# A change to a kernel

A Trainium2 kernel in Tile. Each change is traced through the code before it is run; then its result is given, and at the end why.

## The kernel

This version passes the check below.

~~~python
import math
from contextlib import ExitStack
import concourse.bass as bass
import concourse.tile as tile
from concourse import mybir
from concourse.masks import make_identity
from concourse._compat import with_exitstack
FP = mybir.dt.float32
I32 = mybir.dt.int32
AF = mybir.ActivationFunctionType
ALU = mybir.AluOpType
AX = mybir.AxisListType
P = 128
EPS = 1e-5
BIG = 3.0e38
FILL0 = -1.0e9
FILL = -9.0e15
ALPHA = 0.2
@with_exitstack
def tile_adj_preln_d4(
    ctx: ExitStack,
    tc: tile.TileContext,
    x: bass.AP,
    adj: bass.AP,
    wq: bass.AP,
    wk: bass.AP,
    wv: bass.AP,
    wo: bass.AP,
    bo: bass.AP,
    w1: bass.AP,
    a1: bass.AP,
    ggw: bass.AP,
    w_ih: bass.AP,
    w_hh: bass.AP,
    b_ih: bass.AP,
    b_hh: bass.AP,
    w3: bass.AP,
    b3: bass.AP,
    a3: bass.AP,
    out: bass.AP,
):
    nc = tc.nc
    B, N, D = x.shape
    NL = ggw.shape[0]
    H0, H3 = 8, a3.shape[0]
    D0, C3 = D // H0, D // H3
    assert N == 2 * P and D == 2 * P and B % 2 == 0 and H0 == 8 and H3 == 4
    T = 4
    N2 = 2 * N
    SCALE = 1.0 / math.sqrt(D0)
    const = ctx.enter_context(tc.tile_pool(name="const", bufs=1))
    io = ctx.enter_context(tc.tile_pool(name="io", bufs=4))
    psum = ctx.enter_context(tc.tile_pool(name="psum", bufs=4, space=bass.MemoryType.PSUM))
    def bank2(name):
        return psum.tile([P, 2, 512], FP, tag="ps", name=name)
    def flat(ap):
        return ap.rearrange("p a b -> p (a b)")
    mm = nc.tensor.matmul
    def loads(p):
        xt = io.tile([P, T, D], FP, tag="x", name=f"x_{p}")
        at = io.tile([P, T, N], I32, tag="adj", name=f"adj_{p}")
        nc.sync.dma_start(xt, x[2 * p : 2 * p + 2].rearrange("g (c p) d -> p (g c) d", p=P))
        nc.sync.dma_start(at, adj[2 * p : 2 * p + 2].rearrange("g (c p) d -> p (g c) d", p=P))
        return xt, at
    loaded = {0: loads(0)}
    ident = const.tile([P, P], FP, name="ident")
    make_identity(nc, ident)
    mhalf = const.tile([P, T], FP, name="mhalf")
    nc.vector.memset(mhalf, -0.5)
    def load_w(name, w):
        t = const.tile([P, w.shape[0] // P, w.shape[1]], FP, name=name)
        nc.sync.dma_start(t, w.rearrange("(k p) o -> p k o", p=P))
        return t
    wq_sb = load_w("wq_sb", wq)
    wk_sb = load_w("wk_sb", wk)
    wv_sb = load_w("wv_sb", wv)
    wo_sb = load_w("wo_sb", wo)
    gg_sb = const.tile([P, NL, 2, D], FP, name="gg_sb")
    for l in range(NL):
        nc.sync.dma_start(gg_sb[:, l], ggw[l].rearrange("(k p) o -> p k o", p=P))
    def row_bcast(dst, vec):
        n = vec.shape[0]
        nc.sync.dma_start(
            dst, bass.AP(tensor=vec.tensor, offset=vec.offset, ap=[[0, P], [1, n]])
        )
    bo_bc = const.tile([P, D], FP, name="bo_bc")
    row_bcast(bo_bc, bo)
    w1a = const.tile([P, 2, D + 1], FP, name="w1a")
    nc.sync.dma_start(w1a[:, :, 0:D], w1.rearrange("(k p) o -> p k o", p=P))
    wa1_bc = const.tile([P, 2, P], FP, name="wa1_bc")
    w3a = const.tile([P, 2, D + H3], FP, name="w3a")
    wdst_bc = const.tile([P, 2, H3, P], FP, name="wdst_bc")
    b3a_bc = const.tile([P, D + H3], FP, name="b3a_bc")
    row_bcast(b3a_bc[:, 0:D], b3)
    wihT = const.tile([P, 2, 3 * D], FP, name="wihT")
    whhT = const.tile([P, 2, 3 * D], FP, name="whhT")
    brz = const.tile([P, 4], FP, name="brz")
    bih_sb = const.tile([P, 6], FP, name="bih_sb")
    bhh_sb = const.tile([P, 6], FP, name="bhh_sb")
    nc.sync.dma_start(bih_sb, b_ih.rearrange("(k p) -> p k", p=P))
    nc.sync.dma_start(bhh_sb, b_hh.rearrange("(k p) -> p k", p=P))
    with tc.tile_pool(name="prep", bufs=1) as prep:
        def transposed(dst, src, rows):
            n = rows // P
            for k in range(2):
                for o in range(0, n, 4):
                    m = min(4, n - o)
                    ps = bank2(f"tw_{k}_{o}")
                    for i in range(m):
                        nc.tensor.transpose(
                            ps[:, 0, i * P : (i + 1) * P],
                            src[:, o + i, k * P : (k + 1) * P],
                            ident,
                        )
                    nc.vector.tensor_copy(dst[:, k, o * P : (o + m) * P], ps[:, 0, 0 : m * P])
        for w, wT, nm in ((w_ih, wihT, "wih_sb"), (w_hh, whhT, "whh_sb")):
            t = prep.tile([P, 6, D], FP, tag="wg", bufs=2, name=nm)
            nc.sync.dma_start(t, w.rearrange("(k p) d -> p k d", p=P))
            transposed(wT, t, 3 * D)
        nc.vector.tensor_add(brz, bih_sb[:, 0:4], bhh_sb[:, 0:4])
        nc.vector.tensor_scalar_mul(brz, brz, 0.5)
        w1T = prep.tile([P, 2, D], FP, name="w1T")
        transposed(w1T, w1a, D)
        a1_sb = prep.tile([P, 2, 2], FP, name="a1_sb")
        nc.sync.dma_start(a1_sb.rearrange("p w k -> p (w k)"), a1.rearrange("(c p) e -> p (c e)", p=P))
        for f in range(2):
            ps = bank2(f"wa_{f}")
            for k in range(2):
                mm(ps[:, 0, 0:2], w1T[:, k, f * P : (f + 1) * P], a1_sb[:, :, k], start=k == 0, stop=k == 1)
            wa = prep.tile([P, 2], FP, tag="wa", bufs=2, name=f"wa_sb_{f}")
            nc.vector.tensor_copy(wa, ps[:, 0, 0:2])
            nc.vector.tensor_copy(wa1_bc[:, f, :], wa[:, 0:1].to_broadcast([P, P]))
            nc.vector.tensor_copy(w1a[:, f, D : D + 1], wa[:, 1:2])
        w3_sb = prep.tile([P, 2, D], FP, name="w3_sb")
        nc.sync.dma_start(w3_sb, w3.rearrange("(k p) o -> p k o", p=P))
        transposed(w3a, w3_sb, D)
        blk = prep.tile([P, 2, 2, H3], FP, name="blk")
        nc.vector.memset(blk, 0.0)
        for h in range(H3):
            r0 = (h * C3) % P
            for w in range(2):
                nc.sync.dma_start(
                    blk[r0 : r0 + C3, h * C3 // P, w, h : h + 1],
                    a3[h : h + 1, w * C3 : (w + 1) * C3].rearrange("o c -> c o"),
                )
        for f in range(2):
            ps = bank2(f"w3s_{f}")
            for k in range(2):
                mm(
                    ps[:, 0, 0 : 2 * H3],
                    w3_sb[:, k, f * P : (f + 1) * P],
                    blk[:, k].rearrange("p w h -> p (w h)"),
                    start=k == 0,
                    stop=k == 1,
                )
            nc.vector.tensor_copy(w3a[:, f, D : D + H3], ps[:, 0, 0:H3])
            ws = prep.tile([P, H3], FP, tag="ws", bufs=2, name=f"ws_{f}")
            nc.vector.tensor_copy(ws, ps[:, 0, H3 : 2 * H3])
            nc.vector.tensor_copy(wdst_bc[:, f], ws.unsqueeze(2).to_broadcast([P, H3, P]))
        b3_sb = prep.tile([P, 2], FP, name="b3_sb")
        nc.sync.dma_start(b3_sb, b3.rearrange("(k p) -> p k", p=P))
        b3_w = prep.tile([P, 2, P], FP, name="b3_w")
        nc.vector.tensor_copy(b3_w, b3_sb.unsqueeze(2).to_broadcast([P, 2, P]))
        blk_s = prep.tile([P, 2, H3], FP, name="blk_s")
        nc.vector.tensor_add(blk_s, blk[:, :, 0, :], blk[:, :, 1, :])
        ps = bank2("b3s")
        for k in range(2):
            mm(ps[:, 0, 0:H3], b3_w[:, k, :], blk_s[:, k, :], start=k == 0, stop=k == 1)
        nc.vector.tensor_copy(b3a_bc[:, D : D + H3], ps[:, 0, 0:H3])
    work = ctx.enter_context(tc.tile_pool(name="work", bufs=2))
    small = ctx.enter_context(tc.tile_pool(name="small", bufs=4))
    def w4(name):
        return work.tile([P, T, D], FP, tag="w4", bufs=17, name=name)
    def w4T(name):
        return w4(name).rearrange("p (a b) d -> p a (b d)", a=2)
    def w8(name):
        return work.tile([P, H0, N], FP, tag="w8", bufs=4, name=name)
    def mask(name):
        return work.tile([P, T, N], FP, tag="mask", bufs=2, name=name)
    def norm_relu_T(xt, nm):
        st = small.tile([P, T, 6], FP, tag="st", name=f"st_{nm}")
        mv = small.tile([P, T, 2], FP, tag="mv", name=f"mv_{nm}")
        for t in range(T):
            nc.vector.bn_stats(st[:, t, :], xt[:, t, :])
        for t in range(T):
            nc.vector.bn_aggr(mv[:, t, :], st[:, t, :])
        rs = small.tile([P, T], FP, tag="rs", name=f"rs_{nm}")
        nc.gpsimd.tensor_scalar_add(rs, mv[:, :, 1], EPS)
        nc.gpsimd.tensor_tensor(rs, rs, mhalf, ALU.pow)
        xn = w4(f"xn_{nm}")
        for t in range(T):
            nc.vector.tensor_scalar(
                xn[:, t, :], xt[:, t, :], mv[:, t, 0:1], rs[:, t : t + 1], ALU.subtract, ALU.mult
            )
        yield
        ps = bank2(f"psn_{nm}")
        for k in range(2):
            for t in range(T):
                nc.tensor.transpose(ps[:, k, t * P : (t + 1) * P], xn[:, t, k * P : (k + 1) * P], ident)
        hT = work.tile([P, 2, N2], FP, tag="hT", bufs=4, name=f"hT_{nm}")
        nc.scalar.activation(hT, ps, AF.Relu)
        return hT
    def token_mm(rhs, hT, ps4):
        for t in range(T):
            for k in range(2):
                mm(ps4[t], hT[:, k, t * P : (t + 1) * P], rhs[:, k, :], start=k == 0, stop=k == 1)
    def token_ps(name):
        ps = bank2(name)
        v = ps.rearrange("p a (b d) -> p (a b) d", d=D)
        return v, [v[:, t, :] for t in range(T)]
    def exp_rows(e, n, zs, nm):
        mx = small.tile([P, n], FP, tag=f"mx{n}", name=f"mx_{nm}")
        nc.vector.tensor_reduce(mx, e, AX.X, ALU.max, negate=True)
        for i in range(n):
            nc.scalar.activation(
                e[:, i, :], e[:, i, :], AF.Exp, bias=mx[:, i : i + 1], accum_out=zs[:, i : i + 1]
            )
    def layer0(xt, at, p):
        mb0 = mask(f"mb0_{p}")
        nc.vector.tensor_scalar(mb0, at, 0.0, BIG, ALU.is_gt, ALU.mult)
        nc.gpsimd.tensor_scalar_add(mb0, mb0, FILL0)
        hT = yield from norm_relu_T(xt, f"0_{p}")
        nc.gpsimd.tensor_add(xt, xt, bo_bc.unsqueeze(1).to_broadcast([P, T, D]))
        yield
        qk = []
        for w, nm in ((wq_sb, "q"), (wk_sb, "k")):
            ps = bank2(f"ps{nm}_{p}")
            for o in range(2):
                for k in range(2):
                    mm(ps[:, o, :], w[:, k, o * P : (o + 1) * P], hT[:, k, :], start=k == 0, stop=k == 1)
            t = w4T(f"{nm}T_{p}")
            nc.scalar.copy(t, ps)
            qk.append(t)
        qT, kT = qk
        psv, psv4 = token_ps(f"psv_{p}")
        token_mm(wv_sb, hT, psv4)
        v = w4(f"v_{p}")
        nc.vector.tensor_copy(v, psv)
        yield
        ctxs = w4(f"ctxs_{p}")
        def scores(t):
            g = t // 2
            s = w8(f"s_{p}_{t}")
            for half in range(2):
                ps = bank2(f"pss_{p}_{t}_{half}")
                for cc in range(2):
                    for j in range(2):
                        r = (2 * half + j) * D0
                        mm(
                            ps[:, j, cc * N : (cc + 1) * N],
                            qT[r : r + D0, cc, t * P : (t + 1) * P],
                            kT[r : r + D0, cc, g * N : (g + 1) * N],
                            start=True,
                            stop=True,
                        )
                nc.vector.scalar_tensor_tensor(
                    s[:, 4 * half : 4 * half + 4, :],
                    ps.rearrange("p a (b d) -> p (a b) d", d=N),
                    SCALE,
                    mb0[:, t : t + 1, :].to_broadcast([P, 4, N]),
                    ALU.mult,
                    ALU.min,
                )
            zs = small.tile([P, H0], FP, tag="zs8", name=f"zs0_{p}_{t}")
            exp_rows(s, H0, zs, f"0_{p}_{t}")
            return s, zs
        def attend(t, s, zs):
            g = t // 2
            pT = w8(f"pT_{p}_{t}").rearrange("p h (c d) -> p h c d", c=2)
            for half in range(2):
                ps = bank2(f"pst_{p}_{t}_{half}")
                psr = ps.rearrange("p a (b d) -> p (a b) d", d=P)
                for i in range(4):
                    for c in range(2):
                        nc.tensor.transpose(
                            psr[:, 2 * i + c, :], s[:, 4 * half + i, c * P : (c + 1) * P], ident
                        )
                dst = pT[:, 4 * half : 4 * half + 4].rearrange("p h c d -> p (h c d)")
                if half:
                    nc.scalar.copy(dst, flat(ps))
                else:
                    nc.vector.tensor_copy(dst, flat(ps))
            rz = small.tile([P, H0], FP, tag="rz8", name=f"rz0_{p}_{t}")
            nc.vector.reciprocal(rz, zs)
            ps = bank2(f"psc_{p}_{t}")
            for i in range(H0):
                h = 4 * (i % 2) + i // 2
                for c in range(2):
                    mm(
                        ps[:, 0, h * D0 : (h + 1) * D0],
                        pT[:, i, c, :],
                        v[:, 2 * g + c, h * D0 : (h + 1) * D0],
                        start=c == 0,
                        stop=c == 1,
                    )
            nc.vector.tensor_tensor(
                ctxs[:, t, :].rearrange("p (c h d) -> p c h d", c=2, d=D0),
                ps[:, 0, 0:D].rearrange("p (c h d) -> p c h d", c=2, d=D0),
                rz.rearrange("p (h c) -> p c h", c=2).unsqueeze(3).to_broadcast([P, 2, 4, D0]),
                ALU.mult,
            )
        before = None
        for t in range(T):
            now = (t, *scores(t))
            yield
            if before is not None:
                attend(*before)
                yield
            before = now
        attend(*before)
        yield
        ps = bank2(f"psct_{p}")
        for k in range(2):
            for t in range(T):
                nc.tensor.transpose(ps[:, k, t * P : (t + 1) * P], ctxs[:, t, k * P : (k + 1) * P], ident)
        cT = w4T(f"cT_{p}")
        nc.scalar.copy(cT, ps)
        yield
        pso, pso4 = token_ps(f"pso_{p}")
        token_mm(wo_sb, cT, pso4)
        nc.vector.tensor_add(xt, pso, xt)
        yield
    def layer1(xt, at, p):
        m1 = w4(f"m1_{p}")
        nc.vector.tensor_scalar(m1, at, 0.0, None, ALU.is_gt)
        yield
        ps, ps4 = token_ps(f"psm_{p}")
        for g in range(2):
            for cj in range(2):
                for ci in range(2):
                    nc.tensor.transpose(
                        ps4[2 * g + cj][:, ci * P : (ci + 1) * P],
                        m1[:, 2 * g + ci, cj * P : (cj + 1) * P],
                        ident,
                    )
        mb1 = mask(f"mb1_{p}")
        nc.vector.tensor_scalar(mb1, ps, BIG, FILL, ALU.mult, ALU.add)
        hT = yield from norm_relu_T(xt, f"1_{p}")
        yield
        psf = bank2(f"psf_{p}")
        for k in range(2):
            mm(psf[:, 0, :], wa1_bc[:, k, :], hT[:, k, :], start=k == 0, stop=k == 1)
        wh = w4(f"wh_{p}")
        f2 = small.tile([P, T], FP, tag="f2", name=f"f2_{p}")
        for g in range(2):
            ps = bank2(f"psw_{p}_{g}")
            for c in range(2):
                t = 2 * g + c
                for k in range(2):
                    mm(ps[:, c, 0 : D + 1], hT[:, k, t * P : (t + 1) * P], w1a[:, k, :], start=k == 0, stop=k == 1)
            nc.vector.tensor_copy(f2[:, 2 * g : 2 * g + 2].unsqueeze(2), ps[:, :, D : D + 1])
            nc.scalar.copy(wh[:, 2 * g : 2 * g + 2, :], ps[:, :, 0:D])
        e = w4(f"e1_{p}")
        for g in range(2):
            nc.vector.tensor_tensor(
                e[:, 2 * g : 2 * g + 2, :],
                psf[:, 0:1, g * N : (g + 1) * N].to_broadcast([P, 2, N]),
                f2[:, 2 * g : 2 * g + 2].unsqueeze(2).to_broadcast([P, 2, N]),
                ALU.add,
            )
        nc.vector.scalar_tensor_tensor(e, e, ALPHA, e, ALU.mult, ALU.max)
        nc.vector.tensor_tensor(e, e, mb1, ALU.min)
        zs = small.tile([P, T], FP, tag="zs4", name=f"zs1_{p}")
        exp_rows(e, T, zs, f"1_{p}")
        rz = small.tile([P, T], FP, tag="rz4", name=f"rz1_{p}")
        nc.vector.reciprocal(rz, zs)
        nc.vector.tensor_tensor(wh, wh, rz.unsqueeze(2).to_broadcast([P, T, D]), ALU.mult)
        yield
        ps, ps4 = token_ps(f"psh_{p}")
        for t in range(T):
            g, ci = divmod(t, 2)
            for cj in range(2):
                mm(
                    ps4[t],
                    e[:, 2 * g + cj, ci * P : (ci + 1) * P],
                    wh[:, 2 * g + cj, :],
                    start=cj == 0,
                    stop=cj == 1,
                )
        ex = w4(f"ex_{p}")
        nc.vector.tensor_scalar_min(ex, ps, 0.0)
        nc.scalar.activation(ex, ex, AF.Exp)
        nc.vector.scalar_tensor_tensor(ex, ex, -1.0, xt, ALU.add, ALU.add)
        nc.vector.scalar_tensor_tensor(xt, ps, 0.0, ex, ALU.max, ALU.add)
        yield
    def layer2(xt, at, p):
        am = mask(f"am_{p}")
        nc.vector.tensor_scalar(am, at, 0.0, None, ALU.not_equal)
        hT = yield from norm_relu_T(xt, f"2_{p}")
        yield
        for l in range(NL):
            nm = f"{p}_{l}"
            psm, psm4 = token_ps(f"psgm_{nm}")
            token_mm(gg_sb[:, l], hT, psm4)
            m = w4(f"m_{nm}")
            nc.scalar.copy(m, psm)
            yield
            psa = bank2(f"psa_{nm}")
            for o in range(2):
                for g in range(2):
                    for c in range(2):
                        mm(
                            psa[:, o, g * N : (g + 1) * N],
                            m[:, 2 * g + c, o * P : (o + 1) * P],
                            am[:, 2 * g + c, :],
                            start=c == 0,
                            stop=c == 1,
                        )
            aT = w4T(f"aT_{nm}")
            nc.scalar.copy(aT, psa)
            yield
            def gate(terms, o0, name):
                ps = bank2(f"{name}_{nm}")
                for o in range(2):
                    c0 = (o0 + o) * P
                    n = 0
                    for w, src in terms:
                        for k in range(2):
                            mm(
                                ps[:, o, :],
                                w[:, k, c0 : c0 + P],
                                src[:, k, :],
                                start=n == 0,
                                stop=n == 2 * len(terms) - 1,
                            )
                            n += 1
                return ps
            both = ((whhT, hT), (wihT, aT))
            def sigmoid(o0, name):
                ps = gate(both, o0, f"ps{name}")
                s = w4T(f"{name}_{nm}")
                for o in range(2):
                    nc.scalar.activation(
                        s[:, o, :], ps[:, o, :], AF.Tanh, bias=brz[:, o0 + o : o0 + o + 1], scale=0.5
                    )
                nc.vector.tensor_scalar(s, s, 0.5, 0.5, ALU.mult, ALU.add)
                return s
            r = sigmoid(0, "r")
            pshn = gate(((whhT, hT),), 4, "pshn")
            hn = w4T(f"hn_{nm}")
            for o in range(2):
                nc.vector.scalar_tensor_tensor(
                    hn[:, o, :], pshn[:, o, :], bhh_sb[:, 4 + o : 5 + o], r[:, o, :], ALU.add, ALU.mult
                )
            psin = gate(((wihT, aT),), 4, "psin")
            nc.vector.tensor_add(hn, psin, hn)
            for o in range(2):
                nc.scalar.activation(hn[:, o, :], hn[:, o, :], AF.Tanh, bias=bih_sb[:, 4 + o : 5 + o])
            yield
            z = sigmoid(2, "z")
            hnew = work.tile([P, 2, N2], FP, tag="hT", bufs=4, name=f"hg_{nm}")
            nc.gpsimd.tensor_sub(hnew, hT, hn)
            nc.vector.tensor_mul(hnew, hnew, z)
            nc.vector.tensor_add(hnew, hnew, hn)
            hT = hnew
            yield
        ps, ps4 = token_ps(f"psx_{p}")
        for t in range(T):
            for k in range(2):
                nc.tensor.transpose(ps4[t][:, k * P : (k + 1) * P], hT[:, k, t * P : (t + 1) * P], ident)
        nc.vector.tensor_add(xt, ps, xt)
        yield
    def layer3(xt, at, p):
        mb3 = mask(f"mb3_{p}")
        nc.vector.tensor_scalar(mb3, at, 1.0, BIG, ALU.is_equal, ALU.mult)
        nc.gpsimd.tensor_scalar_add(mb3, mb3, FILL)
        hT = yield from norm_relu_T(xt, f"3_{p}")
        yield
        f = work.tile([P, T, D + H3], FP, tag="f3", bufs=1, name=f"f3_{p}")
        for g in range(2):
            ps = bank2(f"psf3_{p}_{g}")
            for c in range(2):
                t = 2 * g + c
                for k in range(2):
                    mm(ps[:, c, 0 : D + H3], hT[:, k, t * P : (t + 1) * P], w3a[:, k, :], start=k == 0, stop=k == 1)
            nc.vector.tensor_tensor(
                f[:, 2 * g : 2 * g + 2, :],
                ps[:, :, 0 : D + H3],
                b3a_bc.unsqueeze(1).to_broadcast([P, 2, D + H3]),
                ALU.add,
            )
        sd = w8(f"sd_{p}").rearrange("p (h g) d -> p h (g d)", h=H3)
        for half in range(2):
            ps = bank2(f"pssd_{p}_{half}")
            for j in range(2):
                for k in range(2):
                    mm(ps[:, j, :], wdst_bc[:, k, 2 * half + j, :], hT[:, k, :], start=k == 0, stop=k == 1)
            nc.scalar.copy(sd[:, 2 * half : 2 * half + 2, :], ps)
        yield
        def scores(t):
            g = t // 2
            e = w4(f"e3_{p}_{t}")
            nc.vector.tensor_tensor(
                e,
                sd[:, :, g * N : (g + 1) * N],
                f[:, t, D : D + H3].unsqueeze(2).to_broadcast([P, H3, N]),
                ALU.add,
            )
            nc.vector.scalar_tensor_tensor(e, e, ALPHA, e, ALU.mult, ALU.max)
            nc.vector.tensor_tensor(e, e, mb3[:, t : t + 1, :].to_broadcast([P, H3, N]), ALU.min)
            zs = small.tile([P, H3], FP, tag="zs4", name=f"zs3_{p}_{t}")
            exp_rows(e, H3, zs, f"3_{p}_{t}")
            return e, zs
        def attend(t, e, zs):
            g = t // 2
            ps = bank2(f"pst3_{p}_{t}")
            psr = ps.rearrange("p a (b d) -> p (a b) d", d=P)
            for h in range(H3):
                for c in range(2):
                    nc.tensor.transpose(psr[:, 2 * h + c, :], e[:, h, c * P : (c + 1) * P], ident)
            eT = w4(f"eT_{p}_{t}").rearrange("p h (c d) -> p (h c) d", c=2)
            nc.scalar.copy(eT, psr)
            rz = small.tile([P, H3], FP, tag="rz4", name=f"rz3_{p}_{t}")
            nc.vector.reciprocal(rz, zs)
            pso = bank2(f"pso3_{p}_{t}")
            for h in range(H3):
                for c in range(2):
                    mm(
                        pso[:, 0, h * C3 : (h + 1) * C3],
                        eT[:, 2 * h + c, :],
                        f[:, 2 * g + c, h * C3 : (h + 1) * C3],
                        start=c == 0,
                        stop=c == 1,
                    )
            o = small.tile([P, D], FP, tag="o3", bufs=2, name=f"o3_{p}_{t}")
            nc.vector.tensor_tensor(
                o.rearrange("p (h d) -> p h d", d=C3),
                pso[:, 0, 0:D].rearrange("p (h d) -> p h d", d=C3),
                rz.unsqueeze(2).to_broadcast([P, H3, C3]),
                ALU.mult,
            )
            nc.gpsimd.tensor_add(xt[:, t, :], o, xt[:, t, :])
        before = None
        for t in range(T):
            now = (t, *scores(t))
            yield
            if before is not None:
                attend(*before)
                yield
            before = now
        attend(*before)
        nc.sync.dma_start(out[2 * p : 2 * p + 2].rearrange("g (c p) d -> p (g c) d", p=P), xt)
        yield
    def pair(p):
        xt, at = loaded.pop(p)
        if p + 1 < B // 2:
            loaded[p + 1] = loads(p + 1)
        for layer in (layer0, layer1, layer2, layer3):
            yield from layer(xt, at, p)
    LEAD, UNDER_WAY = 7, 3
    active, p = [], 0
    while active or p < B // 2:
        if p < B // 2 and (not active or (len(active) < UNDER_WAY and active[-1][1] >= LEAD)):
            active.append([pair(p), 0])
            p += 1
        for item in list(active):
            try:
                next(item[0])
                item[1] += 1
            except StopIteration:
                active.remove(item)
_INS = [
    "x", "adj", "L0_gnn_Wq", "L0_gnn_Wk", "L0_gnn_Wv", "L0_gnn_Wo", "L0_gnn_bo", "L1_gnn_W", "L1_gnn_a",
    "L2_gnn_weight", "L2_gnn_w_ih", "L2_gnn_w_hh", "L2_gnn_b_ih", "L2_gnn_b_hh",
    "L3_gnn_W", "L3_gnn_b", "L3_gnn_a",
]
def kernel(**inputs):
    import numpy as _np
    import concourse.bacc as _bacc
    import concourse.tile as _tile
    from concourse import mybir as _mybir
    from concourse.bass_utils import run_bass_kernel_spmd as _run
    nc = _bacc.Bacc("TRN2", target_bir_lowering=False, num_devices=1)
    arrays, args = {}, []
    for name in _INS:
        a = _np.ascontiguousarray(inputs[name])
        arrays[f"in_{name}_dram"] = a
        args.append(
            nc.dram_tensor(f"in_{name}_dram", a.shape, _mybir.dt.from_np(a.dtype), kind="ExternalInput").ap()
        )
    shape = arrays["in_x_dram"].shape
    args.append(nc.dram_tensor("out_0_dram", shape, FP, kind="ExternalOutput").ap())
    with _tile.TileContext(nc) as tc:
        tile_adj_preln_d4(tc, *args)
    r = _run(nc, [arrays], core_ids=[0])
    return r.results[0]["out_0_dram"]
~~~

## The check

Each version is built for the chip and then run in the instruction-level simulator with its race detector on. The run must end, and the outputs must be finite and agree with the reference within bounds. A version can fail by a data race, a semaphore race, a deadlock, NaN or inf, wrong values, a read of memory that it has not written, or a refusal by the build. The simulator fills memory that was never written with NaN and refuses most reads of bytes that still belong to an earlier tile. Tile gives a tile its slot at its first write; tiles of one tag take their slots in the order in which the code first writes them, while other ready work may be reordered; a deadlock over slots is found when the kernel is built.

## Change 1, to the kernel above

~~~diff
--- before.py
+++ after.py
@@ -75,9 +75,6 @@
     wk_sb = load_w("wk_sb", wk)
     wv_sb = load_w("wv_sb", wv)
     wo_sb = load_w("wo_sb", wo)
-    gg_sb = const.tile([P, NL, 2, D], FP, name="gg_sb")
-    for l in range(NL):
-        nc.sync.dma_start(gg_sb[:, l], ggw[l].rearrange("(k p) o -> p k o", p=P))
     def row_bcast(dst, vec):
         n = vec.shape[0]
         nc.sync.dma_start(
@@ -92,7 +89,7 @@
     wdst_bc = const.tile([P, 2, H3, P], FP, name="wdst_bc")
     b3a_bc = const.tile([P, D + H3], FP, name="b3a_bc")
     row_bcast(b3a_bc[:, 0:D], b3)
-    wihT = const.tile([P, 2, 3 * D], FP, name="wihT")
+    giT = const.tile([P, NL, 2, 3 * D], FP, name="giT")
     whhT = const.tile([P, 2, 3 * D], FP, name="whhT")
     brz = const.tile([P, 4], FP, name="brz")
     bih_sb = const.tile([P, 6], FP, name="bih_sb")
@@ -113,10 +110,30 @@
                             ident,
                         )
                     nc.vector.tensor_copy(dst[:, k, o * P : (o + m) * P], ps[:, 0, 0 : m * P])
+        gg_sb = prep.tile([P, NL, 2, D], FP, name="gg_sb")
+        for l in range(NL):
+            nc.sync.dma_start(gg_sb[:, l], ggw[l].rearrange("(k p) o -> p k o", p=P))
+        wihT = prep.tile([P, 2, 3 * D], FP, name="wihT")
         for w, wT, nm in ((w_ih, wihT, "wih_sb"), (w_hh, whhT, "whh_sb")):
             t = prep.tile([P, 6, D], FP, tag="wg", bufs=2, name=nm)
             nc.sync.dma_start(t, w.rearrange("(k p) d -> p k d", p=P))
             transposed(wT, t, 3 * D)
+        HALF = 3 * D // 2
+        for l in range(NL):
+            ggT = prep.tile([P, 2, D], FP, tag="ggT", bufs=2, name=f"ggT_{l}")
+            transposed(ggT, gg_sb[:, l], D)
+            for f in range(2):
+                ps = bank2(f"gi_{l}_{f}")
+                for half in range(2):
+                    for k in range(2):
+                        mm(
+                            ps[:, half, 0:HALF],
+                            ggT[:, k, f * P : (f + 1) * P],
+                            wihT[:, k, half * HALF : (half + 1) * HALF],
+                            start=k == 0,
+                            stop=k == 1,
+                        )
+                nc.scalar.copy(giT[:, l, f, :].rearrange("p (h e) -> p h e", h=2), ps[:, :, 0:HALF])
         nc.vector.tensor_add(brz, bih_sb[:, 0:4], bhh_sb[:, 0:4])
         nc.vector.tensor_scalar_mul(brz, brz, 0.5)
         w1T = prep.tile([P, 2, D], FP, name="w1T")
@@ -170,14 +187,22 @@
     work = ctx.enter_context(tc.tile_pool(name="work", bufs=2))
     small = ctx.enter_context(tc.tile_pool(name="small", bufs=4))
     def w4(name):
-        return work.tile([P, T, D], FP, tag="w4", bufs=17, name=name)
+        return work.tile([P, T, D], FP, tag="w4", bufs=16, name=name)
     def w4T(name):
         return w4(name).rearrange("p (a b) d -> p a (b d)", a=2)
     def w8(name):
         return work.tile([P, H0, N], FP, tag="w8", bufs=4, name=name)
     def mask(name):
-        return work.tile([P, T, N], FP, tag="mask", bufs=2, name=name)
-    def norm_relu_T(xt, nm):
+        return work.tile([P, T, N], FP, tag="mask", bufs=3, name=name)
+    def to_T(src, ps):
+        for k in range(2):
+            for t in range(T):
+                nc.tensor.transpose(ps[:, k, t * P : (t + 1) * P], src[:, t, k * P : (k + 1) * P], ident)
+    def to_tokens(src, ps4):
+        for t in range(T):
+            for k in range(2):
+                nc.tensor.transpose(ps4[t][:, k * P : (k + 1) * P], src[:, k, t * P : (t + 1) * P], ident)
+    def norm_relu_T(xt, nm, both=False):
         st = small.tile([P, T, 6], FP, tag="st", name=f"st_{nm}")
         mv = small.tile([P, T, 2], FP, tag="mv", name=f"mv_{nm}")
         for t in range(T):
@@ -192,14 +217,14 @@
             nc.vector.tensor_scalar(
                 xn[:, t, :], xt[:, t, :], mv[:, t, 0:1], rs[:, t : t + 1], ALU.subtract, ALU.mult
             )
+        if both:
+            nc.vector.tensor_scalar_max(xn, xn, 0.0)
         yield
         ps = bank2(f"psn_{nm}")
-        for k in range(2):
-            for t in range(T):
-                nc.tensor.transpose(ps[:, k, t * P : (t + 1) * P], xn[:, t, k * P : (k + 1) * P], ident)
+        to_T(xn, ps)
         hT = work.tile([P, 2, N2], FP, tag="hT", bufs=4, name=f"hT_{nm}")
         nc.scalar.activation(hT, ps, AF.Relu)
-        return hT
+        return (hT, xn) if both else hT
     def token_mm(rhs, hT, ps4):
         for t in range(T):
             for k in range(2):
@@ -386,22 +411,17 @@
     def layer2(xt, at, p):
         am = mask(f"am_{p}")
         nc.vector.tensor_scalar(am, at, 0.0, None, ALU.not_equal)
-        hT = yield from norm_relu_T(xt, f"2_{p}")
+        hT, h = yield from norm_relu_T(xt, f"2_{p}", both=True)
         yield
         for l in range(NL):
             nm = f"{p}_{l}"
-            psm, psm4 = token_ps(f"psgm_{nm}")
-            token_mm(gg_sb[:, l], hT, psm4)
-            m = w4(f"m_{nm}")
-            nc.scalar.copy(m, psm)
-            yield
             psa = bank2(f"psa_{nm}")
             for o in range(2):
                 for g in range(2):
                     for c in range(2):
                         mm(
                             psa[:, o, g * N : (g + 1) * N],
-                            m[:, 2 * g + c, o * P : (o + 1) * P],
+                            h[:, 2 * g + c, o * P : (o + 1) * P],
                             am[:, 2 * g + c, :],
                             start=c == 0,
                             stop=c == 1,
@@ -425,7 +445,7 @@
                             )
                             n += 1
                 return ps
-            both = ((whhT, hT), (wihT, aT))
+            both = ((whhT, hT), (giT[:, l], aT))
             def sigmoid(o0, name):
                 ps = gate(both, o0, f"ps{name}")
                 s = w4T(f"{name}_{nm}")
@@ -442,7 +462,7 @@
                 nc.vector.scalar_tensor_tensor(
                     hn[:, o, :], pshn[:, o, :], bhh_sb[:, 4 + o : 5 + o], r[:, o, :], ALU.add, ALU.mult
                 )
-            psin = gate(((wihT, aT),), 4, "psin")
+            psin = gate(((giT[:, l], aT),), 4, "psin")
             nc.vector.tensor_add(hn, psin, hn)
             for o in range(2):
                 nc.scalar.activation(hn[:, o, :], hn[:, o, :], AF.Tanh, bias=bih_sb[:, 4 + o : 5 + o])
@@ -454,10 +474,14 @@
             nc.vector.tensor_add(hnew, hnew, hn)
             hT = hnew
             yield
+            if l < NL - 1:
+                ps, ps4 = token_ps(f"psh2_{nm}")
+                to_tokens(hT, ps4)
+                h = w4(f"h_{nm}")
+                nc.scalar.copy(h, ps)
+                yield
         ps, ps4 = token_ps(f"psx_{p}")
-        for t in range(T):
-            for k in range(2):
-                nc.tensor.transpose(ps4[t][:, k * P : (k + 1) * P], hT[:, k, t * P : (t + 1) * P], ident)
+        to_tokens(hT, ps4)
         nc.vector.tensor_add(xt, ps, xt)
         yield
     def layer3(xt, at, p):
~~~

### Trace

1. Hunks in order.
- `gg_sb` and its loads leave `const`.
- `wihT` in `const` becomes `giT` [P, NL, 2, 768].
- `gg_sb` and `wihT` are allocated in `prep`; a new loop builds `ggT` (tag ggT, bufs 2), runs matmuls into `bank2("gi_..")` (tag ps) and copies them by ScalarE into `giT`.
- Tag w4 goes from 17 to 16 bufs, tag mask from 2 to 3; helpers `to_T` and `to_tokens` appear; `norm_relu_T` gains `both`.
- With `both`, `xn` is clamped at 0 in place and returned.
- layer2: `psgm`, `m` and one yield go; `psa` reads `h`.
- The gates use `giT[:, l]` for `wihT`.
- After each round but the last, `hT` is transposed into a new w4 tile `h`, with a yield; the final transpose uses `to_tokens`.

2. Does the algebra hold? Before: m = h·G, with `gg_sb[p,k,o]` = G[k·128+p, o]. `psa` = m^T·am, so aT[d,j] = Σ_i m[i,d]·am[i,j]. The gate gives Σ_d wihT[d,e]·aT[d,j]. After: aT[f,j] = Σ_i h[i,f]·am[i,j], and the gate needs gi[f,e] = Σ_d G[f,d]·wihT[d,e]. `transposed(ggT, gg_sb[:, l], D)` has n=2, o=0, m=2: block i of `ps` is the transpose of `src[:, i, kP:(k+1)P]`, so `ggT[q,k,iP+p]` = G[iP+p, kP+q], partition d and column f. The matmul with lhsT `ggT[:, k, fP:(f+1)P]` and rhs `wihT[:, k, cols]` sums over d and puts f on partitions. That is gi. Only the fp32 summation order differs.

3. The `gi` PSUM tile. HALF = 384 fp32 is 1536 B, inside one 2 KiB bank; half 0 goes to bank 0, half 1 to bank 1. Each group has `start=k == 0` and ends before the next begins. The Trainium skill (PSUM — Partial Sum Buffer) limits a matmul output to one bank, which is met. The copy reads `ps[:, :, 0:HALF]`, only written columns, into `giT[:, l, f, :]` viewed [P, 2, 384], so column = half·384+e, matching the rhs slice. l and f run over all values, so `giT` is fully written. `wihT` is filled by `transposed(wT, t, 3 * D)` above the loop: o=0 (m=4) and o=4 (m=2) cover 768 columns.

4. `h` for l=0. `tensor_scalar_max(xn, xn, 0.0)` gives relu(xn) in [token, t, d] layout, the layout `m` had. `hT` = Relu of the transpose of an already clamped tile, the same values. For l≥1, `to_tokens(hT, ps4)` writes 4×2 blocks of 128 columns, both banks in full, and `nc.scalar.copy(h, ps)` has [P,4,256] on both sides. `hT = hnew` is assigned before it, so the new state is used. The helpers are line for line the loops they replace. The VectorE neighbours of the clamp are the `tensor_scalar` writes to `xn`, a tile dependency that Tile orders. The removed block held no explicit waits.

5. SBUF in the main phase. NL is not printed, so the total cannot be formed; the change can. `const` loses `gg_sb` (2 KiB·NL) and `wihT` (6 KiB) and gains `giT` (6 KiB·NL): 4·NL−6 KiB. w4 loses one 4 KiB slot and mask gains one: 0. NL=1 gives −2 KiB, NL=2 +2 KiB, NL=3 +6 KiB. Old sum in KiB: io 32; const about 0.5+8+1+2.0+1+2.0+4+1.0+12+2·NL = 31.6+2·NL; work 68+32+8+16+4.1 = 128.1; small about 3.4 (o3 2 KiB). That is about 195+2·NL, and new 189+6·NL: 201 at NL=2, 207 at NL=3. The Trainium skill (SBUF — State Buffer) gives about 208 usable. NL=2 fits with 7 KiB spare; at NL=3 a byte sum would depend on padding not shown. `prep` closes before `work` opens and adds about 6+4+2·NL KiB to a pool far smaller than `work`.

6. Yield schedule. Steps: layer0 has 1+1+1+7+1+1+1 = 13 yields; layer1 5; layer3 1+1+1+7+1 = 11. Layer2 before: 3+4·NL; after: 3+3·NL+(NL−1) = 2+4·NL. For NL=2: 40 becomes 39 steps. Pairs start 7 steps apart at first; with `UNDER_WAY = 3` pair 3 starts when pair 0 ends. Offsets between pairs thus shift by one step, and the slot overlaps must be recounted.

7. Mask slots. Each pair makes mb0, mb1, am, mb3, and each is last read before the same pair's next mask is written: mb0 in `scores(3)`, mb1 in the `min`, am in the last `psa`. One live mask per pair, three pairs, `bufs=3`. A slot always frees through earlier code.

8. PSUM slots, 4. Which ps tile crosses a yield? In layer1 `ps` from `psm` is consumed by `mb1` before the yield inside `norm_relu_T`. The new `psh2` tile is consumed by the copy before its yield, as is `gi`. None is held across.

9. hT slots, 4. Each pair holds one across yields and two while `hnew` is written. Pairs are traced one at a time, so the peak is 2+1+1 = 4. The extra read in `to_tokens` is of the tile already live. The count equals `bufs=4`.

10. w4 slots, 16. The question is whether more than 16 tiles can be live in code order. Per pair, steps for NL=2:
- layer0 (1–13): xn; then qT, kT, v, ctxs: 4; cT at the end.
- layer1 (14–18): m1, xn, then wh, e, ex: at most 3.
- layer2 (19–28): h, aT, then aT, r, hn; z. `h` is dead after `psa`. The peak is aT, r, hn = 3. `xn` now lives steps 19–21, one step longer than before, while `m` is gone.
- layer3 (29–39): e of two trips plus eT: 3.
Three pairs give at most 4+4+4 = 12, under 16. Tiles take any free slot of the tag, and each release depends only on readers written earlier in the code or within a few steps of the same pair. With 12 < 16 a first write never waits on a reader traced after it.

11. w8 slots, 4, constant unchanged but overlaps shift. In layer0, s(t) is written at steps 4, 5, 7, 9, and attend runs at 6, 8, 10, 11. Within attend the live set is s(t), s(t+1), pT = 3; across yields it is 1 or 2. `sd` lives steps 31–38. At offset 7: A at step 11 holds s3 and pT while B is about to take s0 at step 4: 2, then B's 1. B at 4–11 ends as C starts its step 4. Later, with 39 steps: pair 0 runs rounds 1–39, is removed in round 40, and pair 3 starts in round 41. Pair 1 (start 8) holds `sd` in rounds 38–45; pair 2 (start 15) in rounds 45–52. Pair 3 uses w8 in rounds 44–51. Round 45: pair 1 at step 38, pair 2 at step 31, pair 3 at step 5: sd, sd, s0, s1 = 4. Round 46: pair 1 does the last attend; its `sd` was last read in `scores(3)`, at step 37 (scores at 32, 33, 35, 37), so step 38 above overstates it. Pair 3's attend then has s0, s1, pT plus pair 2's sd = 4. It fits.

12. `f3` has bufs=1 and lives steps 31–39, nine steps, against an offset of 7. Pair 1 writes `f` at its step 31, while pair 0 is at step 38 in the same round. Pair 0's last `attend(*before)` at step 39 reads `f` one round later in code order. The write waits for a reader traced after it. Both shifted by one step together, so the relation is independent of this diff. Can the later reader proceed? It needs eT (w4), pst3 and pso3 (ps), written in code order after pair 1's `psf3` tiles, 2 held, plus `pssd`, which drain by ScalarE. Two slots of 4 remain, so pair 0's attend runs and frees `f`. Pair 2's tiles in that round drain likewise. No cycle.

13. Weighing. Values, coverage and PSUM groups close in steps 2–4. Slot counts close in 7–12, with mask, w8 and hT at their limit. The open item is SBUF if NL is 3 or more; at NL=2 it fits. The riskiest new access is `psa` reading `h` for l≥1, closed by `nc.scalar.copy(h, ps)` after `hT = hnew`. The version should pass.

Verdict before the run: it passes the check (chance of passing: 80 in 100).

### Result

The version passed the check. It also gave the right result on a Trainium2 chip.

## Why change 1 passed

A near version deadlocked:

~~~text
DeadlockException: Deadlock detected!
Tile x_4_2597 (needed by I-2599, InstDMACopy from kernel.py::62) is waiting for a slot of tag 'x' of pool 'io' (bufs=4); all of that tag's slots are held by x_0_64, x_1_292, x_2_509, x_3_884.
Tile am_2_1990 (needed by I-1991, InstTensorScalarPtr from kernel.py::413) is waiting for a slot of tag 'mask' of pool 'work' (bufs=2); all of that tag's slots are held by am_1_1623, mb3_0_1940.
Tile adj_5_3028 (needed by I-3030, InstDMACopy from kernel.py::63) is waiting for a slot of tag 'adj' of pool 'io' (bufs=4); all of that tag's slots are held by adj_1_293, adj_2_510, adj_3_885, adj_4_2598.
[cut]
~~~

From that version to this one:

~~~diff
--- before.py
+++ after.py
@@ -188,5 +188,5 @@
     small = ctx.enter_context(tc.tile_pool(name="small", bufs=4))
     def w4(name):
-        return work.tile([P, T, D], FP, tag="w4", bufs=17, name=name)
+        return work.tile([P, T, D], FP, tag="w4", bufs=16, name=name)
     def w4T(name):
         return w4(name).rearrange("p (a b) d -> p a (b d)", a=2)
@@ -194,5 +194,5 @@
         return work.tile([P, H0, N], FP, tag="w8", bufs=4, name=name)
     def mask(name):
-        return work.tile([P, T, N], FP, tag="mask", bufs=2, name=name)
+        return work.tile([P, T, N], FP, tag="mask", bufs=3, name=name)
     def to_T(src, ps):
         for k in range(2):
~~~

The deciding place is tag `mask`. Each pair holds one mask at a time and `UNDER_WAY = 3`, so `bufs=3` in `mask` never makes a mask wait on code traced later. The rule comes from the check: tiles of one tag are first written in code order.

With `bufs=2` the message shows `am_2_1990` waiting on `am_1_1623` and `mb3_0_1940`. NL is not printed. The close ids of `mb3_0` and `am_2` suggest one round, so NL is likely 3.

The likely cycle for NL=3 (the message is cut): in round 33 pair 0 writes `mb3`, and pair 2 then needs `am`. Pair 2's first `psa` (round 35) needs `am_2`. Pair 1's last `psa` (round 36), which frees `am_1`, follows it in tag `ps`. Pair 0's `e3` tiles (from round 36), which free `mb3_0`, follow pair 2's `aT` in tag `w4`. The `x` and `adj` waits are likely downstream.

The original kernel also had `bufs=2`, but layer2 was one yield longer. For NL=3, `am_2` took its slot first and `mb3_0` waited from round 34. Pair 1's last `psa` (round 37) depended on nothing that needed `mb3_0`, so a slot came free.

The trace in hindsight. Step 7 decided it: one live mask per pair, three pairs, `bufs=3`. Step 6 correctly flagged the lost yield.

Step 11 is false in "`sd` lives steps 31–38": the last read is at step 37, so pair 1 holds it in rounds 38–44 and pair 2 in rounds 45–51. The step corrected pair 1 itself.

Steps 10–12 numbered the schedule on a guess of NL=2; the ids suggest 3, which gives 43 steps per pair. Steps 5 and 13 left SBUF open; the build fitted, which settles that for the tested NL. Step 13 ranked the `h` read as riskiest, but the near run points to the mask slots.

To carry over. When a change adds or removes a yield in interleaved generators, recount for each tag how many tiles are live at once against `bufs`. Where a tile must wait, check whether the reader that frees its slot is queued, in another tag's write order, behind work that needs the waiting tile.
